# A change to a kernel

A Trainium2 kernel in raw Bass. Each change is traced through the code before it is run; then its result is given, and at the end why.

## The inputs

The reference program's inputs, by name, type and shape:

~~~text
x: float32 [32, 64, 128]
ctx_512: float32 [32, 64, 64]
itok_BxS2xS_0_7: int32 [32, 64, 64]
L0_attn_W_dkv: float32 [128, 32]
L0_attn_W_uk: float32 [32, 512]
L0_attn_W_uv: float32 [32, 512]
L0_attn_W_dq: float32 [128, 64]
L0_attn_W_uq: float32 [64, 512]
L0_attn_W_qr: float32 [64, 256]
L0_attn_W_kr: float32 [128, 32]
L0_attn_W_out: float32 [512, 128]
L0_attn_idx_wq: float32 [128, 256]
L0_attn_idx_wk: float32 [128, 64]
L0_attn_idx_w: float32 [4]
L0_attn_raw_delta: float32 [16]
L0_xattn_proj_in: float32 [8, 256, 128]
L0_xattn_proj_out: float32 [8, 128, 256]
L0_ffn_router_w: float32 [8, 128]
L0_ffn_router_b: float32 [8]
L0_ffn_w1: float32 [8, 1024, 128]
L0_ffn_b1: float32 [8, 1024]
L0_ffn_w2: float32 [8, 128, 512]
L0_ffn_b2: float32 [8, 128]
L1_attn_in_proj_w: float32 [512, 128]
L1_attn_conv_w: float32 [256, 4]
L1_attn_conv_b: float32 [256]
L1_attn_x_proj_w: float32 [40, 256]
L1_attn_dt_proj_w: float32 [256, 8]
L1_attn_dt_proj_b: float32 [256]
L1_attn_A_log: float32 [256, 16]
L1_attn_D: float32 [256]
L1_attn_conv_wb: float32 [256, 4]
L1_attn_conv_bb: float32 [256]
L1_attn_x_proj_wb: float32 [40, 256]
L1_attn_dt_proj_wb: float32 [256, 8]
L1_attn_dt_proj_bb: float32 [256]
L1_attn_A_b_log: float32 [256, 16]
L1_attn_D_b: float32 [256]
L1_attn_out_proj_w: float32 [128, 256]
L1_xattn_ln1_g: float32 [128]
L1_xattn_ln1_b: float32 [128]
L1_xattn_ln2_g: float32 [128]
L1_xattn_ln2_b: float32 [128]
L1_xattn_a1_wq: float32 [16, 128, 32]
L1_xattn_a1_wk: float32 [16, 128, 32]
L1_xattn_a1_wv: float32 [16, 128, 32]
L1_xattn_a1_li1_w: float32 [512, 128]
L1_xattn_a1_li1_b: float32 [128]
L1_xattn_a1_lnx_g: float32 [128]
L1_xattn_a1_lnx_b: float32 [128]
L1_xattn_a1_lny_g: float32 [128]
L1_xattn_a1_lny_b: float32 [128]
L1_xattn_a1_ln3_g: float32 [128]
L1_xattn_a1_ln3_b: float32 [128]
L1_xattn_a1_li2_w: float32 [128, 512]
L1_xattn_a1_li2_b: float32 [512]
L1_xattn_a1_li3_w: float32 [512, 128]
L1_xattn_a1_li3_b: float32 [128]
L1_xattn_a2_wq: float32 [16, 128, 32]
L1_xattn_a2_wk: float32 [16, 64, 32]
L1_xattn_a2_wv: float32 [16, 64, 32]
L1_xattn_a2_li1_w: float32 [512, 128]
L1_xattn_a2_li1_b: float32 [128]
L1_xattn_a2_lnx_g: float32 [128]
L1_xattn_a2_lnx_b: float32 [128]
L1_xattn_a2_lny_g: float32 [64]
L1_xattn_a2_lny_b: float32 [64]
L1_xattn_a2_ln3_g: float32 [128]
L1_xattn_a2_ln3_b: float32 [128]
L1_xattn_a2_li2_w: float32 [128, 512]
L1_xattn_a2_li2_b: float32 [512]
L1_xattn_a2_li3_w: float32 [512, 128]
L1_xattn_a2_li3_b: float32 [128]
L1_ffn_g_info: float32 [12, 2, 128]
L1_ffn_W_qkv: float32 [128, 384]
L1_ffn_W_proj: float32 [128, 128]
L1_ffn_b_proj: float32 [128]
~~~

## The kernel

This version passes the check below. Parts that the changes do not touch are left out, as marked.

~~~python
from contextlib import ExitStack, contextmanager
import numpy as np
import concourse.bass as bass
from concourse import mybir
F32 = mybir.dt.float32
BF16 = mybir.dt.bfloat16
I32 = mybir.dt.int32
ALU = mybir.AluOpType
ACT = mybir.ActivationFunctionType
AX = mybir.AxisListType.X
P = 128
SEQ = 64
NSEQ = 32
TOK = SEQ * NSEQ
CH = 512
NCH = TOK // CH
BCH = CH // SEQ
PAIR = 2 * SEQ
NPAIR = CH // PAIR
BIG = float(2.0 ** 100)
EXPERTS = 8
STATE = 16
REG = 5
def rope_tables():
    half = 16
# ... lines 26 to 133 left out
def pack(parts):
    where, at = {}, 0
# ... lines 136 to 139 left out
    whole = np.zeros((P, at), np.float32)
    for name, a in parts.items():
        rows, c, shape = where[name]
        whole[:rows, c:c + int(np.prod(shape))] = a.reshape(rows, -1)
    return whole, where
class Core:
    def __init__(self, nc, ctx):
        self.nc, self.ctx, self.sems, self.w = nc, ctx, [], {}
    def keep(self, name, shape, dt=F32):
        return self.ctx.enter_context(self.nc.sbuf_tensor(name, shape, dt))
    def sem(self, name):
        s = self.stage_ctx.enter_context(self.nc.semaphore(name))
        self.sems.append(s)
        return s
# ... lines 154 to 163 left out
class Count:
    def __init__(self, eng, sem):
        self.eng, self.sem, self.n = eng, sem, 0
    def __call__(self, ins):
        self.n += 1
        ins.then_inc(self.sem, 1)
        self.eng.wait_ge(self.sem, self.n)
def groups(ap, k=SEQ):
    return ap.rearrange("p (g k) -> p g k", k=k)
def spread(ap, n):
    return ap.unsqueeze(2).to_broadcast([ap.shape[0], ap.shape[1], n])
def layer_norm(k, tag, outs, src=None, total=None, rows=P, halves=2):
# ... lines 176 to 178 left out
    summed, centered, squared, meaned, rooted, chain = (k.sem(f"{tag}_{s}") for s in (
        "summed", "centered", "squared", "meaned", "rooted", "chain"))
    with ExitStack() as ctx:
# ... lines 182 to 186 left out
        cut = lambda t, h: t[0:rows, h * n:(h + 1) * n]
# ... lines 188 to 190 left out
        def _(pe):
            for h in range(halves):
                if total:
                    pe.wait_ge(summed, h + 1)
                nc.tensor.matmul(cps(h), center[0:rows], cut(z, h), start=True, stop=True).then_inc(centered, 1)
            for h in range(halves):
                pe.wait_ge(squared, h + 1)
                nc.tensor.matmul(vps(h), mean[0:rows], cut(sq, h), start=True, stop=True).then_inc(meaned, 1)
        @block.scalar
        def _(act):
            for h in range(halves):
                act.wait_ge(centered, h + 1)
                nc.scalar.activation(cut(sq, h), cps(h), ACT.Square).then_inc(squared, 1)
            for h in range(halves):
                act.wait_ge(meaned, h + 1)
                nc.scalar.activation(cut(rstd, h), vps(h), ACT.Ln, bias=w["eps"][0:rows]).then_inc(rooted, 1)
                act.wait_ge(rooted, 2 * h + 1)
                nc.scalar.activation(cut(rstd, h), cut(rstd, h), ACT.Exp, scale=-0.5).then_inc(rooted, 1)
        @block.vector
        def _(dve):
            link = Count(dve, chain)
            for h in range(halves if total else 0):
                parts = total["parts"]
                for i, part in enumerate(parts):
                    dst = cut(z, h)
                    first = cut(total["psum"], h) if i == 0 else dst
                    if i == 0 and total.get("bias") is not None:
                        ins = nc.vector.scalar_tensor_tensor(dst, first, total["bias"], cut(part, h), ALU.add, ALU.add)
                    else:
                        ins = nc.vector.tensor_tensor(dst, first, cut(part, h), ALU.add)
                    if i + 1 < len(parts):
                        link(ins)
                ins.then_inc(summed, 1)
            for h in range(halves):
                dve.wait_ge(rooted, 2 * h + 2)
                for dst, gain, shift in outs:
                    if gain is None:
                        nc.vector.tensor_tensor(cut(dst, h), cps(h), cut(rstd, h), ALU.mult)
                    else:
                        link(nc.vector.scalar_tensor_tensor(cut(tmp, h), cps(h), gain, cut(rstd, h), ALU.mult, ALU.mult))
# ... lines 231 to 393 stand in the diff
    with nc.Block() as block:
        @block.sync
        def _(sp):
            for name, _ in PACKS:
                sp.dma_start(k.packs[name][:, :], aps[name]).then_inc(loaded, 16)
            sp.wait_ge(loaded, 16 * len(PACKS))
    for name, _ in PACKS:
        for part, (rows, at, shape) in where[name].items():
            n = int(np.prod(shape))
            ap = k.packs[name][0:rows, at:at + n]
            if len(shape) == 2:
                ap = ap.rearrange("p (a b) -> p a b", b=shape[1])
            if len(shape) == 3:
                ap = ap.rearrange("p (a b c) -> p a b c", b=shape[1], c=shape[2])
            k.w[part] = ap
def setup(k):
    nc, w = k.nc, k.w
    wq = k.keep("wq0", [64, 8, 96])
    wvo = k.keep("wvo0", [P, 2, P])
    rope = k.keep("rope", [64, SEQ])
    decay = k.keep("decay", [P, 2, 2, STATE])
    guide = k.keep("guide", [P, 2])
    foldb = k.keep("foldb", [96, 32], BF16)
    k.w.update(wq0=wq, wvo0=wvo, rope=rope, decay=decay, guide=guide, foldb=foldb)
    s_pe, s_act, s_dve = k.sem("setup_pe"), k.sem("setup_act"), k.sem("setup_dve")
    with nc.sbuf_tensor("turn", [64, 8], F32) as turn, nc.sbuf_tensor("unit", [P, 4], F32) as unit, \
            nc.sbuf_tensor("ropet", [64, SEQ], F32) as ropet, nc.Block() as block:
# ... lines 421 to 428 left out
            ins.then_inc(s_pe, 1)
            pe.wait_ge(s_act, 1)
            nc.tensor.matmul(k.ps[2][:, 0:1], w["heads8"], unit[:, 0:1], start=True, stop=True).then_inc(s_pe, 1)
        @block.scalar
        def _(act):
            link = Count(act, s_act)
            link(nc.scalar.activation(unit[:, 0:1], w["qg"], ACT.Square))
            act.wait_ge(s_pe, 2)
            link(nc.scalar.activation(unit[:, 1:2], k.ps[2][:, 0:1], ACT.Ln))
            link(nc.scalar.activation(unit[:, 2:3], unit[:, 1:2], ACT.Exp, scale=-0.5))
            for d in range(2):
                link(nc.scalar.activation(decay[:, d], w[f"alog{d}"], ACT.Exp))
            link(nc.scalar.activation(turn[:, 0:1], w["delta"], ACT.Exp, scale=-1.0))
            nc.scalar.activation(wq[:, :, 64:96], k.ps[0][0:64, 0:256].rearrange("p (h c) -> p h c", h=8), ACT.Copy)
            link(nc.scalar.activation(wvo[:, :, :], k.ps[1][:, 0:256].rearrange("p (t c) -> p t c", t=2), ACT.Copy))
            act.wait_ge(s_dve, 3)
            link(nc.scalar.activation(turn[:, 4:5], turn[:, 3:4], ACT.Sin))
            link(nc.scalar.activation(turn[:, 5:6], turn[:, 2:3], ACT.Sin, scale=3.141592))
        @block.vector
        def _(dve):
            link = Count(dve, s_dve)
            dve.wait_ge(s_act, 6)
# ... lines 451 to 457 stand in the diff
            link(nc.vector.tensor_copy(wq[:, :, 0:64], w["qr4"]))
            dve.wait_ge(s_act, 9)
            link(nc.vector.tensor_tensor(turn[:, 6:7], turn[:, 5:6], turn[:, 5:6], ALU.mult))
            link(nc.vector.tensor_scalar(turn[:, 7:8], turn[:, 6:7], -2.0, 1.0, ALU.mult, ALU.add))
            link(nc.vector.tensor_scalar(ropet[:, :], w["ropeU"], turn[:, 7:8], None, ALU.mult))
            link(nc.vector.scalar_tensor_tensor(rope[:, :], w["ropeW"], turn[:, 4:5], ropet[:, :], ALU.mult, ALU.add))
def attn0(k):
    nc, w, X = k.nc, k.w, k.X
    with ExitStack() as ctx:
        sb = lambda n, s: ctx.enter_context(nc.sbuf_tensor(f"a0_{n}", s, F32))
        lat, Q, K, V, O = sb("lat", [64, CH]), sb("q", [96, 4, BCH, 2, SEQ]), sb("k", [96, CH]), sb("v", [P, NPAIR, 32]), sb("o", [P, 2, CH])
        with nc.sbuf_tensor("a0_soft", [64, 2, CH], F32) as soft, nc.sbuf_tensor("a0_kr", [64, CH], F32) as kr:
            raw, latd, bounded, logd, turned, vdone, folded = (k.sem(f"a0_{s}") for s in (
                "raw", "latd", "bounded", "logd", "turned", "vdone", "folded"))
            chain, achain = k.sem("a0_chain"), k.sem("a0_achain")
            table = w["rope"][:, :].unsqueeze(1).to_broadcast([64, BCH, SEQ])
            bank = lambda i: k.ps[i % 4]
            with nc.Block() as block:
                @block.tensor
                def _(pe):
                    nc.tensor.matmul(k.ps[4][0:64, :], w["wdq"], X[:, :], start=True, stop=True).then_inc(latd, 1)
                    nc.tensor.matmul(bank(0)[0:96, :], w["wkv"], X[:, :], start=True, stop=True).then_inc(raw, 1)
                    for p in range(NPAIR):
                        ins = nc.tensor.matmul(k.ps[5][:, 32 * p:32 * p + 32], X[:, p * PAIR:(p + 1) * PAIR], w["wkv"][:, 64:96],
# ... lines 482 to 484 left out
                    for h in range(8):
                        if h >= 3:
                            pe.wait_ge(turned, h - 2)
                        nc.tensor.matmul(bank(h + 1)[0:96, :], w["wq0"][:, h, :], lat[:, :], start=True, stop=True).then_inc(raw, 1)
                    pe.wait_ge(turned, 1)
                    nc.tensor.matmul(k.ps[6][0:64, :], w["fold64"], kr[:, :], start=True, stop=True).then_inc(folded, 1)
                @block.scalar
                def _(act):
                    act.wait_ge(latd, 1)
                    nc.scalar.activation(lat[:, :], k.ps[4][0:64, :], ACT.Copy).then_inc(latd, 1)
                    link = Count(act, achain)
                    for i in range(9):
                        dst = groups(K[64:96, :]) if i == 0 else Q[64:96, (i - 1) // 2, :, (i - 1) % 2, :]
# ... lines 498 to 500 left out
                        nc.scalar.activation(soft[:, i % 2, :], soft[:, i % 2, :], ACT.Ln, bias=1.0).then_inc(logd, 1)
# ... lines 502 to 506 left out
                def _(dve):
                    link = Count(dve, chain)
                    def bound(i):
                        dve.wait_ge(raw, i + 1)
                        nc.vector.tensor_scalar(soft[:, i % 2, :], bank(i)[0:64, :], 40.0, None, ALU.min).then_inc(bounded, 1)
                    bound(0)
                    for i in range(9):
# ... lines 514 to 517 left out
                        dst = groups(kr[:, :]) if i == 0 else Q[0:64, (i - 1) // 2, :, (i - 1) % 2, :]
                        ins = nc.vector.tensor_tensor(dst, groups(soft[:, i % 2, :]), table, ALU.mult)
                        ins.then_inc(turned, 1)
                        dve.wait_ge(turned, i + 1)
        attention(k, "a0a", Q, K, V, float(96 ** -0.5), True, O)
        done = k.sem("a0_out")
# ... lines 524 to 529 left out
def moe(k):
    nc, w, X = k.nc, k.w, k.X
    sent, picked, gated, gates_sb, hidden, scaled = (k.sem(f"moe_{s}") for s in (
        "sent", "picked", "gated", "gates_sb", "hidden", "scaled"))
    NT = 2 * EXPERTS
    with ExitStack() as ctx:
        sb = lambda n, s, dt=F32: ctx.enter_context(nc.sbuf_tensor(f"moe_{n}", s, dt))
# ... lines 537 to 546 left out
        def _(pe):
            def hide(i):
                if i >= 4:
                    pe.wait_ge(scaled, i - 3)
                nc.tensor.matmul(k.ps[i % 4][:, :], w["pin"][:, i * P:(i + 1) * P], X[:, :], start=True, stop=True).then_inc(hidden, 1)
            hide(0)
            hide(1)
            for e in range(EXPERTS):
# ... lines 555 to 557 left out
                for s in range(2):
                    rows = slice(64 * s, 64 * s + 64)
# ... lines 560 to 569 left out
        def _(act):
            for e in range(EXPERTS):
                act.wait_ge(gated, e + 1)
                b = 4 + 2 * (e % 2)
                dst = gate[:, e, :].rearrange("p (n s q) -> p s n q", s=2, q=SEQ)
# ... lines 575 to 578 left out
        def _(dve):
            dve.wait_ge(sent, 32)
            for e in range(EXPERTS):
                nc.vector.scalar_tensor_tensor(mine[:, e, :], pick[:, :], float(e), weight[:, :], ALU.is_equal,
                                               ALU.mult).then_inc(picked, 1)
            for i in range(NT):
                dve.wait_ge(hidden, i + 1)
                dve.wait_ge(gates_sb, i // 2 + 1)
                nc.vector.scalar_tensor_tensor(H[:, i % 4, :], k.ps[i % 4][:, :], 0.0, gate[:, i // 2, :], ALU.max,
                                               ALU.mult).then_inc(scaled, 1)
    layer_norm(k, "moen", [(X, None, None)], total={"z": k.Z, "psum": k.ps[7], "parts": [X]})
def ffn(k):
    nc, w, X = k.nc, k.w, k.X
    T = CH // P
    with ExitStack() as ctx:
        sb = lambda n, s, dt=F32: ctx.enter_context(nc.sbuf_tensor(f"ffn_{n}", s, dt))
        L, hot, eq, hot2 = (sb(n, [P, T, EXPERTS]) for n in ("l", "hot", "eq", "hot2"))
        best, second, pr, ex = (sb(n, [P, T]) for n in ("best", "second", "pr", "ex"))
        G = sb("g", [P, EXPERTS, T])
        gate, S, H, O, acc = (sb("gate", [P, EXPERTS, CH]), sb("s", [P, 2, CH]), sb("h", [P, 2, 4, CH]), sb("o", [P, 2, CH]),
                              sb("acc", [P, CH]))
        logits, chain, raised, chosen, gated, gates_sb = (k.sem(f"ffn_{s}") for s in (
            "logits", "chain", "raised", "chosen", "gated", "gates_sb"))
        with nc.Block() as block:
# ... lines 603 to 616 left out
            def _(act):
                act.wait_ge(chain, 13)
                nc.scalar.activation(ex[:, :], ex[:, :], ACT.Exp).then_inc(raised, 1)
                for e in range(EXPERTS):
                    act.wait_ge(gated, e + 1)
                    nc.scalar.activation(gate[:, e, :], k.ps[1 + e % 2][:, :], ACT.Copy).then_inc(gates_sb, 1)
            @block.vector
            def _(dve):
# ... lines 625 to 646 left out
                tt(G[:, :, :].rearrange("p e t -> p t e"), hot[:, :, :], hot2[:, :, :], ALU.add).then_inc(chosen, 1)
        up, silud, hidden, down, weighed, summed = (k.sem(f"ffn_{s}") for s in (
            "up", "silud", "hidden", "down", "weighed", "summed"))
        with nc.Block() as block:
            @block.tensor
            def _(pe):
# ... lines 653 to 659 left out
                for e in range(EXPERTS):
                    for f in range(4):
# ... lines 662 to 664 left out
                        for half in range(2):
                            at = e * 1024 + (4 * half + f) * P
# ... lines 667 to 681 left out
            def _(dve):
                def weigh(e):
                    dve.wait_ge(down, e + 1)
                    if e >= 2:
                        dve.wait_ge(summed, e - 1)
                    nc.vector.scalar_tensor_tensor(O[:, e % 2, :], k.ps[4 + e % 2][:, :], w["b2"][:, e:e + 1], gate[:, e, :],
                                                   ALU.add, ALU.mult).then_inc(weighed, 1)
                for e in range(EXPERTS):
                    if e >= 2:
                        dve.wait_ge(down, e - 1)
                    for f in range(4):
                        i = 4 * e + f
                        dve.wait_ge(silud, i + 1)
                        nc.vector.scalar_tensor_tensor(H[:, e % 2, f, :], k.ps[2 + i % 2][:, :], w["b1"][:, e, 4 + f:5 + f],
                                                       S[:, i % 2, :], ALU.add, ALU.mult).then_inc(hidden, 1)
# ... lines 697 to 700 left out
            def _(pool):
                for e in range(EXPERTS):
# ... lines 703 to 705 left out
                    else:
                        pool.wait_ge(summed, e)
                        nc.gpsimd.tensor_tensor(acc[:, :], acc[:, :], O[:, e % 2, :], ALU.add).then_inc(summed, 1)
        layer_norm(k, "ffnn", [(X, None, None)], total={"z": k.Z, "psum": acc, "parts": [X]})
def mamba(k):
    nc, w, X = k.nc, k.w, k.X
    with ExitStack() as ctx:
        sb = lambda n, s, dt=F32: ctx.enter_context(nc.sbuf_tensor(f"mb_{n}", s, dt))
        U, ZS = sb("u", [P, 2, 2, CH]), sb("zs", [P, 2, 2, CH])
        back = lambda ap: groups(ap)[:, :, ::-1]
        turned, cleared, inx, inz, padded, convd, chain, actd = (k.sem(f"mb_{s}") for s in (
            "turned", "cleared", "inx", "inz", "padded", "convd", "chain", "actd"))
        with nc.sbuf_tensor("mb_xr", [P, CH], F32) as XR, nc.sbuf_tensor("mb_pad", [P, 4, BCH, SEQ + 3], F32) as pad, \
                nc.sbuf_tensor("mb_conv", [P, 2, CH], F32) as conv, nc.Block() as block:
            @block.tensor
            def _(pe):
                for i in range(4):
                    d, t = divmod(i, 2)
                    if i == 2:
                        pe.wait_ge(turned, 1)
                    src = XR if d else X
                    nc.tensor.matmul(k.ps[i][:, :], w["inT"][:, t * P:(t + 1) * P], src[:, :], start=True, stop=True).then_inc(inx, 1)
# ... lines 728 to 733 left out
            def _(act):
                for i in range(4):
                    act.wait_ge(inx, i + 1)
                    nc.scalar.activation(pad[:, i, :, 3:], groups(k.ps[i][:, :]), ACT.Copy).then_inc(padded, 1)
                for i in range(4):
                    d, t = divmod(i, 2)
                    act.wait_ge(inz, i + 1)
                    nc.scalar.activation(ZS[:, d, t, :], k.ps[4 + i][:, :], ACT.Silu)
                for i in range(4):
                    d, t = divmod(i, 2)
                    act.wait_ge(convd, i + 1)
                    nc.scalar.activation(U[:, d, t, :], conv[:, i % 2, :], ACT.Silu, bias=w[f"convb{d}"][:, t:t + 1]).then_inc(actd, 1)
                nc.scalar.preload_act_table_set("natural_log_exp_and_others")
            @block.vector
            def _(dve):
                link = Count(dve, chain)
                nc.vector.tensor_copy(groups(XR[:, :]), back(X[:, :])).then_inc(turned, 1)
                dve.wait_ge(cleared, 1)
                for i in range(4):
                    d, t = divmod(i, 2)
                    dve.wait_ge(padded, i + 1)
                    if i >= 2:
                        dve.wait_ge(actd, i - 1)
                    cw, dst = w[f"convw{d}"], groups(conv[:, i % 2, :])
                    link(nc.vector.tensor_scalar(dst, pad[:, i, :, 0:SEQ], cw[:, t, 0:1], None, ALU.mult))
                    for j in range(1, 4):
                        ins = nc.vector.scalar_tensor_tensor(dst, pad[:, i, :, j:j + SEQ], cw[:, t, j:j + 1], dst, ALU.mult, ALU.add)
                        if j < 3:
                            link(ins)
# ... lines 763 to 769 stand in the diff
            def _(pe):
                for d in range(2):
                    for t in range(2):
                        ins = nc.tensor.matmul(k.ps[d][0:104, :], w[f"xproj{d}"][:, t, :], U[:, d, t, :], start=t == 0, stop=t == 1)
                    ins.then_inc(xproj, 1)
                for d in range(2):
                    pe.wait_ge(cut, d + 1)
                    for t in range(2):
                        nc.tensor.matmul(k.ps[2 + 2 * d + t][:, :], w[f"dtw{d}"][96:104, t * P:(t + 1) * P], low[96:104, d, :],
                                         start=True, stop=True, tile_position=(96, 0)).then_inc(rates, 1)
            @block.scalar
            def _(act):
                for d in range(2):
                    act.wait_ge(xproj, d + 1)
                    nc.scalar.activation(low[96:104, d, :], k.ps[d][96:104, :], ACT.Copy).then_inc(cut, 1)
                link = Count(act, achain)
                for i in range(4):
                    d, t = divmod(i, 2)
                    act.wait_ge(rated, i + 1)
                    link(nc.scalar.activation(DT[:, d, t, :], DT[:, d, t, :], ACT.Exp))
                    nc.scalar.activation(DT[:, d, t, :], DT[:, d, t, :], ACT.Ln, bias=1.0).then_inc(soft, 1)
            @block.vector
            def _(dve):
                link = Count(dve, bchain)
                for d in range(2):
                    dve.wait_ge(xproj, d + 1)
                    link(nc.vector.tensor_copy(BC[:, d, :], k.ps[d][0:96, :]))
                    link(nc.vector.tensor_tensor(low[0:96, d, :], k.ps[d][0:96, :], BC[:, d, :], ALU.subtract))
                    nc.vector.tensor_copy(BC[32:64, d, :], low[32:64, d, :])
                    link(nc.vector.tensor_copy(mid[64:96, d, :], low[64:96, d, :]))
                    nc.vector.tensor_tensor(BC[64:96, d, :], low[64:96, d, :], mid[64:96, d, :], ALU.subtract)
                    for t in range(2):
                        i = 2 * d + t
                        dve.wait_ge(rates, i + 1)
                        nc.vector.tensor_scalar(DT[:, d, t, :], k.ps[2 + i][:, :], w[f"dtb{d}"][:, t:t + 1], 40.0, ALU.add,
                                                ALU.min).then_inc(rated, 1)
                for i in range(4):
                    d, t = divmod(i, 2)
# ... lines 808 to 842 stand in the diff
                    d, n = divmod(i, STATE)
                    act.wait_ge(ins_rep, i + 1)
                    if i >= 2:
                        act.wait_ge(fed_in, i - 1)
                    nc.scalar.activation(bR[:, i % 2, :], k.ps[i % 2][:, :], ACT.Copy).then_inc(in_sb, 1)
                    if i >= 2:
                        act.wait_ge(ran, i - 1)
                    for t in range(2):
                        ins = nc.scalar.activation(dA[:, i % 2, t * CH:(t + 1) * CH], DT[:, d, t, :], ACT.Exp,
                                                   scale=w["decay"][:, d, t, n:n + 1])
                    ins.then_inc(decayed, 1)
            @block.gpsimd
            def _(pool):
                for i in range(NI):
                    d, n = divmod(i, STATE)
                    pool.wait_ge(in_sb, i + 1)
                    if i >= 2:
# ... lines 860 to 872 stand in the diff
                    dve.wait_ge(ran, i + 1)
                    dve.wait_ge(outs_rep, i + 1)
                    if i >= 2:
                        dve.wait_ge(added, i - 1)
                    nc.vector.tensor_tensor(hC[:, i % 2, :].rearrange("p (t c) -> p t c", t=2),
                                            st[:, :].rearrange("p (t c) -> p t c", t=2),
                                            k.ps[2 + i % 2][:, :].unsqueeze(1).to_broadcast([P, 2, CH]), ALU.mult).then_inc(read, 1)
        skipped, gatedy, outd, dchain = (k.sem(f"mb_{s}") for s in ("skipped", "gatedy", "outd", "dchain"))
        with nc.Block() as block:
            @block.vector
            def _(dve):
                for i in range(4):
                    d, t = divmod(i, 2)
                    nc.vector.scalar_tensor_tensor(DU[:, d, t, :], U[:, d, t, :], w[f"dskip{d}"][:, t:t + 1], k.ps[4 + i][:, :],
                                                   ALU.mult, ALU.add).then_inc(skipped, 1)
                link = Count(dve, dchain)
                dve.wait_ge(outd, 1)
                link(nc.vector.tensor_tensor(k.Z[:, :], k.ps[0][:, :], X[:, :], ALU.add))
                dve.wait_ge(outd, 2)
                link(nc.vector.tensor_tensor(groups(k.Z[:, :]), groups(k.Z[:, :]), back(k.ps[1][:, :]), ALU.add))
            @block.gpsimd
            def _(pool):
                for i in range(4):
                    d, t = divmod(i, 2)
                    pool.wait_ge(skipped, i + 1)
                    nc.gpsimd.tensor_tensor(DU[:, d, t, :], DU[:, d, t, :], ZS[:, d, t, :], ALU.mult).then_inc(gatedy, 1)
# ... lines 899 to 907 left out
def project(k, tag, jobs):
    nc = k.nc
    done, by_act, by_dve = (k.sem(f"{tag}_{s}") for s in ("done", "by_act", "by_dve"))
    bank = lambda i, dst: k.ps[i % 8][:dst.shape[0], 0:dst.shape[1]]
    with nc.Block() as block:
# ... lines 913 to 921 left out
        def _(act):
            for i in range(0, len(jobs), 2):
                act.wait_ge(done, i + 1)
                nc.scalar.activation(jobs[i][0], bank(i, jobs[i][0]), ACT.Copy).then_inc(by_act, 1)
        @block.vector
        def _(dve):
            for i in range(1, len(jobs), 2):
                dve.wait_ge(done, i + 1)
                nc.vector.tensor_copy(jobs[i][0], bank(i, jobs[i][0])).then_inc(by_dve, 1)
def mha(k, m, tag, x, xn, yn, yrows, masked, xo, parts, outs):
    nc, w = k.nc, k.w
    y = lambda t: t[0:yrows]
    with ExitStack() as ctx:
        sb = lambda n, s: ctx.enter_context(nc.sbuf_tensor(f"{tag}_{n}", s, F32))
        O = sb("o", [P, 4, CH])
        with nc.sbuf_tensor(f"{tag}_q", [P, 4, CH], F32) as Q, nc.sbuf_tensor(f"{tag}_k", [P, 4, CH], F32) as K, \
                nc.sbuf_tensor(f"{tag}_v", [P, NPAIR, 512], F32) as V:
# ... lines 939 to 948 left out
    with nc.sbuf_tensor(f"{tag}_hn", [P, CH], F32) as hn, nc.sbuf_tensor(f"{tag}_h", [P, 4, CH], F32) as H:
        layer_norm(k, f"{tag}_n3", [(hn, w[m + "ln3_g"], w[m + "ln3_b"])],
                   total={"z": xo, "psum": k.ps[7], "bias": w[m + "li1_b"], "parts": [x]})
        up, gelud = k.sem(f"{tag}_up"), k.sem(f"{tag}_gelud")
# ... lines 953 to 967 left out
def cross(k):
    nc, w, X = k.nc, k.w, k.X
    with ExitStack() as ctx:
        sb = lambda n, s: ctx.enter_context(nc.sbuf_tensor(f"ca_{n}", s, F32))
        x1, x3, xn, yn, xo, context = (sb(n, [P, CH]) for n in ("x1", "x3", "xn", "yn", "xo", "context"))
        sent = k.sem("ca_sent")
# ... lines 974 to 984 left out
def similarity(k):
    nc, w, X = k.nc, k.w, k.X
    names = ("queried", "squared", "summed", "rooted", "aligned", "similar", "kept")
    queried, squared, summed, rooted, aligned, similar, kept = (k.sem(f"si_{s}") for s in names)
    cols = bass.ds(k.chunk * CH, CH)
    with nc.sbuf_tensor("si_sq", [P, CH], F32) as sq, nc.sbuf_tensor("si_r", [P, CH], F32) as root, nc.Block() as block:
        @block.tensor
        def _(pe):
            nc.tensor.matmul(k.ps[0][:, :], w["qnat"], X[:, :], start=True, stop=True).then_inc(queried, 1)
# ... lines 994 to 998 left out
        def _(act):
# ... lines 1000 to 1004 left out
            nc.scalar.activation(root[:, :], root[:, :], ACT.Exp, scale=-0.5).then_inc(rooted, 1)
        @block.sync
        def _(sp):
            sp.dma_start(k.final[:, cols], X[:, :]).then_inc(kept, 16)
            sp.wait_ge(kept, 16)
        @block.vector
        def _(dve):
            dve.wait_ge(rooted, 2)
            nc.vector.tensor_tensor(root[:, :], root[:, :], k.ps[0][:, :], ALU.mult).then_inc(aligned, 1)
            dve.wait_ge(similar, 1)
            nc.vector.tensor_copy(k.sim[:, cols], k.ps[2][0:2, :])
def last(k):
# ... lines 1017 to 1019 left out
    with k.stage():
        chain, cleared = k.sem("cl_chain"), k.sem("cl_cleared")
        with nc.sbuf_tensor("cl_span", [2, 4], F32) as span, nc.Block() as block:
# ... lines 1023 to 1037 left out
    with nc.Fori(0, NCH) as chunk:
        with k.stage():
            cols = bass.ds(chunk * CH, CH)
            with ExitStack() as ctx:
                sb = lambda n, s: ctx.enter_context(nc.sbuf_tensor(f"la_{n}", s, F32))
                O, X, Z = sb("o", [P, 4, CH]), k.X, k.Z
                qm, km = sb("qm", [2, CH]), sb("km", [2, CH])
                with nc.sbuf_tensor("la_q", [P, 4, CH], F32) as Q, nc.sbuf_tensor("la_k", [P, 4, CH], F32) as K, \
                        nc.sbuf_tensor("la_v", [P, NPAIR, 512], F32) as V:
                    fetched, mchain = k.sem("la_fetched"), k.sem("la_mchain")
                    with nc.Block() as block:
                        @block.sync
                        def _(sp):
                            sp.dma_start(X[:, :], k.final[:, cols]).then_inc(fetched, 16)
# ... lines 1052 to 1065 left out
                    with nc.Block() as block:
                        @block.vector
                        def _(dve):
                            for j in range(4):
                                rows = slice(32 * j, 32 * j + 32)
                                src = Q[rows, :, :].rearrange("p t (b q) -> p t b q", q=SEQ)[:, :, :, 0:REG]
# ... lines 1072 to 1080 left out
            stored = k.sem("stored")
            with nc.Block() as block:
                @block.sync
                def _(sp):
                    sp.dma_start(k.aps["out"][:, cols], k.X[:, :]).then_inc(stored, 16)
                    sp.wait_ge(stored, 16)
STAGES = [attn0, moe, ffn, mamba, cross, similarity]
def build(nc, where, aps, upto=99):
    with ExitStack() as ctx:
        k = Core(nc, ctx)
        psum = ctx.enter_context(nc.psum_tensor("psum", [P, 8, 512], F32))
        k.ps_all = psum
        k.ps = [psum[:, i, :] for i in range(8)]
# ... lines 1094 to 1098 left out
        k.X, k.Z = k.keep("X", [P, CH]), k.keep("Z", [P, CH])
        k.final = nc.dram_tensor("between", (P, TOK), F32, kind="Internal").ap()
        k.sim = k.keep("sim", [2, TOK])
        with nc.Fori(0, NCH) as chunk:
            k.chunk = chunk
            with k.stage():
                sent = k.sem("x_sent")
                with nc.Block() as block:
                    @block.sync
                    def _(sp):
                        sp.dma_start(k.X[:, :], aps["xT"][:, bass.ds(chunk * CH, CH)]).then_inc(sent, 16)
# ... lines 1110 to 1116 left out
            if upto < 6:
                with k.stage():
                    stored = k.sem("x_stored")
# ... lines 1120 to 1135 left out
    for n, src in (("gatew", a["ctx_512"]), ("pick", a["itok_BxS2xS_0_7"])):
# ... lines 1137 to 1145 left out
~~~

## The check

Each version is built for the chip and then run in the instruction-level simulator with its race detector on. The run must end, and the outputs must be finite and agree with the reference within bounds. A version can fail by a data race, a semaphore race, a deadlock, NaN or inf, wrong values, a read of memory that it has not written, or a refusal by the build. The simulator fills memory that was never written with NaN and refuses most reads of bytes that still belong to an earlier tile.

## Change 1, to the kernel above

~~~diff
--- before.py
+++ after.py
@@ -231,163 +231,170 @@
                         link(nc.vector.tensor_scalar(cut(dst, h), cut(tmp, h), shift, None, ALU.add))
 def attention(k, tag, q, key, v, scale, narrow, out, masked=False, regs=None):
     nc, w = k.nc, k.w
-    G = 8 if narrow else 16
-    NX = 2 if regs is not None else 0
+    G = 8
+    W = G * SEQ
+    X = PAIR if regs is not None else 0
     NT = 2 if narrow else 4
+    PARTS = 1 if narrow else 2
+    NI = NPAIR * PARTS
+    extra = lambda i: X and i % PARTS == 0
     scored, lowered, expd, maskd, normed, turned, turned_sb, mixed, mixed_sb, chain = (k.sem(f"{tag}_{s}") for s in (
         "scored", "lowered", "expd", "maskd", "normed", "turned", "turned_sb", "mixed", "mixed_sb", "chain"))
     with ExitStack() as ctx:
         sb = lambda n, s: ctx.enter_context(nc.sbuf_tensor(f"{tag}_{n}", s, F32))
-        prob = sb("prob", [P, 2, (G + NX) * SEQ])
-        kept = sb("kept", [P, 2, G * SEQ]) if masked else prob
-        probT = sb("probT", [P, 2, (G + NX) * SEQ])
-        top = sb("top", [P, 2, G + NX])
-        whole = sb("whole", [P, 2, G + NX])
+        prob = sb("prob", [P, 2, W + X])
+        kept = sb("kept", [P, 2, W]) if masked else prob
+        probT = sb("probT", [P, 2, W])
+        extraT = sb("extraT", [P, 2, X]) if X else None
+        top = sb("top", [P, 2, G + X // SEQ])
+        whole = sb("whole", [P, 2, G + X // SEQ])
         block = ctx.enter_context(nc.Block())
-        def score_views(p):
-            if narrow:
-                return [(groups(k.ps[p % 2][:, 0:512]), 0)]
-            views = [(k.ps_all[:, 0:4, 0:256].rearrange("p n (g k) -> p n g k", k=SEQ), 0)]
-            if NX:
-                views.append((groups(k.ps[0][:, 256:256 + NX * SEQ]), G))
-            return views
-        def turn_bank(p, c):
-            if narrow:
-                return k.ps[2 + p % 2][:, c * P:(c + 1) * P]
-            if c == 8:
-                return k.ps[1][:, 256:384]
-            return k.ps[4 + c // 4][:, c % 4 * P:(c % 4 + 1) * P]
+        def scores_of(i):
+            return k.ps[i % 2][:, 0:W] if narrow else k.ps_all[:, 2 * (i % 2):2 * (i % 2) + 2, 0:256]
+        extra_scores, extra_turned = k.ps[0][:, 256:256 + X], k.ps[1][:, 256:256 + X]
+        turn_bank = lambda i: k.ps[(2 if narrow else 4) + i % 2]
         def mix(p, b):
-            base = (4 if narrow else 6) + b
             n = NT * SEQ
-            return k.ps[base][:, p % 2 * n:(p % 2 + 1) * n].rearrange("p (t q) -> p t q", t=NT)
+            return k.ps[(4 if narrow else 6) + b][:, p % 2 * n:(p % 2 + 1) * n].rearrange("p (t q) -> p t q", t=NT)
         @block.tensor
         def _(pe):
-            def score(p):
-                if narrow and p >= 2:
-                    pe.wait_ge(lowered, p - 1)
-                if not narrow and p >= 1:
-                    pe.wait_ge(lowered, p)
+            def score(i):
+                p, part = divmod(i, PARTS)
+                if i >= 2:
+                    pe.wait_ge(lowered, i - 1)
                 for b in range(2):
                     tok = slice(p * PAIR + b * SEQ, p * PAIR + (b + 1) * SEQ)
                     if narrow:
                         for hp in range(4):
-                            ins = nc.tensor.matmul(k.ps[p % 2][:, hp * P + b * SEQ:hp * P + (b + 1) * SEQ],
-                                                   q[:, hp, 2 * p + b].rearrange("r h q -> r (h q)"), key[:, tok], start=True, stop=True)
+                            ins = nc.tensor.matmul(k.ps[i % 2][:, hp * P + b * SEQ:hp * P + (b + 1) * SEQ],
+                                                   q[:, hp, 2 * p + b].rearrange("r h q -> r (h q)"), key[:, tok],
+                                                   start=True, stop=True)
                         continue
                     for t in range(4):
-                        for j in range(4):
+                        for j in range(2 * part, 2 * part + 2):
                             at = (t // 2) * P + b * SEQ
-                            ins = nc.tensor.matmul(k.ps[j][t % 2 * 64:t % 2 * 64 + 64, at:at + SEQ],
+                            ins = nc.tensor.matmul(k.ps[2 * part + j % 2][t % 2 * 64:t % 2 * 64 + 64, at:at + SEQ],
                                                    q[32 * j:32 * j + 32, t, tok], key[32 * j:32 * j + 32, t, tok],
                                                    start=True, stop=True)
-                        if NX:
-                            ins = nc.tensor.matmul(k.ps[0][32 * t:32 * t + 32, 256 + b * SEQ:256 + (b + 1) * SEQ],
+                        if extra(i):
+                            ins = nc.tensor.matmul(extra_scores[32 * t:32 * t + 32, b * SEQ:(b + 1) * SEQ],
                                                    regs[:, t, 2 * p + b, :], key[:, t, tok], start=True, stop=True)
                 ins.then_inc(scored, 1)
-            score(0)
-            for p in range(NPAIR):
-                if p + 1 < NPAIR:
-                    score(p + 1)
-                pe.wait_ge(normed, p + 1)
-                if p >= (2 if narrow else 1):
-                    pe.wait_ge(turned_sb, p - 1 if narrow else p)
-                for c in range((G + NX) // 2):
-                    src = prob if c >= G // 2 else kept
-                    ins = nc.tensor.transpose(turn_bank(p, c), src[:, p % 2, c * P:(c + 1) * P], w["ident"])
+            def turn(i):
+                pe.wait_ge(normed, i + 1)
+                if i >= 2:
+                    pe.wait_ge(turned_sb, i - 1)
+                for c in range(4):
+                    ins = nc.tensor.transpose(turn_bank(i)[:, c * P:(c + 1) * P], kept[:, i % 2, c * P:(c + 1) * P], w["ident"])
+                if extra(i):
+                    ins = nc.tensor.transpose(extra_turned, prob[:, i % 2, W:], w["ident"])
                 ins.then_inc(turned, 1)
-                pe.wait_ge(turned_sb, p + 1)
-                if p >= 2:
+            def weigh(i):
+                p, part = divmod(i, PARTS)
+                pe.wait_ge(turned_sb, i + 1)
+                if p >= 2 and part == 0:
                     pe.wait_ge(mixed_sb, p - 1)
                 for b in range(2):
                     rows = slice(b * SEQ, (b + 1) * SEQ)
                     for t in range(NT):
-                        for j in range(4):
+                        for j in range(4) if narrow else range(2 * part, 2 * part + 2):
                             h = 4 * t + j
                             if narrow:
                                 vh, c, half = v[rows, p, :], h // 2, h % 2
                             else:
-                                vh, c, half = v[rows, p, 32 * h:32 * h + 32], 2 * j + t // 2, t % 2
+                                vh, c, half = v[rows, p, 32 * h:32 * h + 32], 2 * (j % 2) + t // 2, t % 2
                             at = c * P + half * SEQ
                             o = mix(p, b)[32 * j:32 * j + 32, t, :]
-                            ins = nc.tensor.matmul(o, vh, probT[rows, p % 2, at:at + SEQ], start=True, stop=not NX,
+                            ins = nc.tensor.matmul(o, vh, probT[rows, i % 2, at:at + SEQ], start=True, stop=not X,
                                                    tile_position=(b * SEQ, 32 * j))
-                            if NX:
-                                at = 8 * P + 32 * t + REG * j
-                                ins = nc.tensor.matmul(o[:, 0:REG], vh, probT[rows, p % 2, at:at + REG], start=False,
+                            if X:
+                                at = 32 * t + REG * j
+                                ins = nc.tensor.matmul(o[:, 0:REG], vh, extraT[rows, p % 2, at:at + REG], start=False,
                                                        stop=True, tile_position=(b * SEQ, 32 * j))
                 ins.then_inc(mixed, 1)
+            score(0)
+            score(1)
+            for i in range(NI):
+                turn(i)
+                if i + 2 < NI:
+                    score(i + 2)
+                weigh(i)
         @block.vector
         def _(dve):
             link = Count(dve, chain)
-            def lower(p):
-                dve.wait_ge(scored, p + 1)
-                if p >= 2:
-                    dve.wait_ge(turned, p - 1)
-                for view, g0 in score_views(p):
-                    n = G if g0 == 0 else NX
-                    dst = top[:, p % 2, g0:g0 + n]
-                    if len(view.shape) == 4:
-                        dst = dst.rearrange("p (n g) -> p n g", n=4)
-                    ins = nc.vector.tensor_reduce(dst, view, AX, ALU.max)
+            def lower(i):
+                dve.wait_ge(scored, i + 1)
+                if i >= 2:
+                    dve.wait_ge(turned, i - 1)
+                    if masked:
+                        dve.wait_ge(maskd, i - 1)
+                n = 1 if narrow else 2
+                four = lambda a: a.rearrange("p (n g k) -> p n g k", n=n, k=SEQ)
+                src = four(scores_of(i)) if narrow else scores_of(i).rearrange("p n (g k) -> p n g k", k=SEQ)
+                tops = top[:, i % 2, 0:G].rearrange("p (n g) -> p n g", n=n)
+                ins = nc.vector.tensor_reduce(tops, src, AX, ALU.max)
+                if extra(i):
+                    ins = nc.vector.tensor_reduce(top[:, i % 2, G:], groups(extra_scores), AX, ALU.max)
                 link(ins)
-                for view, g0 in score_views(p):
-                    n = G if g0 == 0 else NX
-                    if len(view.shape) == 4:
-                        for j in range(4):
-                            ins = nc.vector.tensor_tensor(groups(prob[:, p % 2, j * 256:(j + 1) * 256]), view[:, j],
-                                                          spread(top[:, p % 2, 4 * j:4 * j + 4], SEQ), ALU.subtract)
-                    else:
-                        ins = nc.vector.tensor_tensor(groups(prob[:, p % 2, g0 * SEQ:(g0 + n) * SEQ]), view,
-                                                      spread(top[:, p % 2, g0:g0 + n], SEQ), ALU.subtract)
+                ins = nc.vector.tensor_tensor(four(prob[:, i % 2, 0:W]), src,
+                                              tops.unsqueeze(3).to_broadcast([P, n, G // n, SEQ]), ALU.subtract)
+                if extra(i):
+                    ins = nc.vector.tensor_tensor(groups(prob[:, i % 2, W:]), groups(extra_scores),
+                                                  spread(top[:, i % 2, G:], SEQ), ALU.subtract)
                 ins.then_inc(lowered, 1)
-            def norm(p):
-                dve.wait_ge(expd, p + 1)
-                link(nc.vector.tensor_reduce(whole[:, p % 2, :], groups(prob[:, p % 2, :]), AX, ALU.add))
-                link(nc.vector.reciprocal(whole[:, p % 2, :], whole[:, p % 2, :]))
-                if NX:
-                    link(nc.vector.tensor_scalar(whole[:, p % 2, 0:G], whole[:, p % 2, 0:G], w["regscale"], None, ALU.mult))
-                    link(nc.vector.tensor_scalar(whole[:, p % 2, G:], whole[:, p % 2, G:], 0.5, None, ALU.mult))
+            def norm(i):
+                n = W + (X if extra(i) else 0)
+                g = n // SEQ
+                dve.wait_ge(expd, i + 1)
+                link(nc.vector.tensor_reduce(whole[:, i % 2, 0:g], groups(prob[:, i % 2, 0:n]), AX, ALU.add))
+                link(nc.vector.reciprocal(whole[:, i % 2, 0:g], whole[:, i % 2, 0:g]))
+                if X:
+                    ins = nc.vector.tensor_scalar(whole[:, i % 2, 0:G], whole[:, i % 2, 0:G], w["regscale"], None, ALU.mult)
+                    if extra(i):
+                        ins = nc.vector.tensor_scalar(whole[:, i % 2, G:], whole[:, i % 2, G:], 0.5, None, ALU.mult)
+                    link(ins)
                 if masked:
-                    dve.wait_ge(maskd, p + 1)
-                nc.vector.tensor_tensor(groups(kept[:, p % 2, :]), groups(kept[:, p % 2, :]),
-                                        spread(whole[:, p % 2, :], SEQ), ALU.mult).then_inc(normed, 1)
+                    dve.wait_ge(maskd, i + 1)
+                nc.vector.tensor_tensor(groups(kept[:, i % 2, 0:n]), groups(kept[:, i % 2, 0:n]),
+                                        spread(whole[:, i % 2, 0:g], SEQ), ALU.mult).then_inc(normed, 1)
             lower(0)
-            for p in range(NPAIR):
-                if p + 1 < NPAIR:
-                    lower(p + 1)
-                norm(p)
+            for i in range(NI):
+                if i + 1 < NI:
+                    lower(i + 1)
+                norm(i)
         @block.gpsimd
         def _(pool):
-            for p in range(NPAIR if masked else 0):
-                pool.wait_ge(expd, p + 1)
-                if p >= 2:
-                    pool.wait_ge(turned, p - 1)
-                nc.gpsimd.tensor_tensor(groups(kept[:, p % 2, :]), groups(prob[:, p % 2, :]),
+            for i in range(NI if masked else 0):
+                pool.wait_ge(expd, i + 1)
+                if i >= 2:
+                    pool.wait_ge(turned, i - 1)
+                nc.gpsimd.tensor_tensor(groups(kept[:, i % 2, :]), groups(prob[:, i % 2, :]),
                                         w["later"].unsqueeze(1).to_broadcast([P, G, SEQ]), ALU.mult).then_inc(maskd, 1)
+        def output(p, act):
+            act.wait_ge(mixed, (p + 1) * PARTS)
+            for b in range(2):
+                ins = nc.scalar.activation(out[:, :, p * PAIR + b * SEQ:p * PAIR + (b + 1) * SEQ], mix(p, b), ACT.Copy)
+            ins.then_inc(mixed_sb, 1)
         @block.scalar
         def _(act):
-            def exp(p):
-                act.wait_ge(lowered, p + 1)
-                nc.scalar.activation(prob[:, p % 2, :], prob[:, p % 2, :], ACT.Exp, scale=scale).then_inc(expd, 1)
+            def exp(i):
+                n = W + (X if extra(i) else 0)
+                act.wait_ge(lowered, i + 1)
+                nc.scalar.activation(prob[:, i % 2, 0:n], prob[:, i % 2, 0:n], ACT.Exp, scale=scale).then_inc(expd, 1)
             exp(0)
-            for p in range(NPAIR):
-                if p + 1 < NPAIR:
-                    exp(p + 1)
-                act.wait_ge(turned, p + 1)
-                if p >= 2:
-                    act.wait_ge(mixed, p - 1)
-                if narrow:
-                    nc.scalar.activation(probT[:, p % 2, :], k.ps[2 + p % 2][:, 0:512], ACT.Copy).then_inc(turned_sb, 1)
-                else:
-                    if NX:
-                        nc.scalar.activation(probT[:, p % 2, 8 * P:], k.ps[1][:, 256:384], ACT.Copy)
-                    nc.scalar.activation(probT[:, p % 2, 0:8 * P].rearrange("p (n c) -> p n c", n=2),
-                                         k.ps_all[:, 4:6, :], ACT.Copy).then_inc(turned_sb, 1)
-                act.wait_ge(mixed, p + 1)
-                for b in range(2):
-                    ins = nc.scalar.activation(out[:, :, p * PAIR + b * SEQ:p * PAIR + (b + 1) * SEQ], mix(p, b), ACT.Copy)
-                ins.then_inc(mixed_sb, 1)
+            for i in range(NI):
+                p, part = divmod(i, PARTS)
+                if i + 1 < NI:
+                    exp(i + 1)
+                act.wait_ge(turned, i + 1)
+                if i >= 2:
+                    act.wait_ge(mixed, i - 1)
+                if extra(i):
+                    nc.scalar.activation(extraT[:, p % 2, :], extra_turned, ACT.Copy)
+                nc.scalar.activation(probT[:, i % 2, :], turn_bank(i)[:, :], ACT.Copy).then_inc(turned_sb, 1)
+                if i >= 1 and (i - 1) % PARTS == PARTS - 1:
+                    output((i - 1) // PARTS, act)
+            output(NPAIR - 1, act)
 def load(k, aps, where):
     nc = k.nc
     loaded = k.sem("loaded")
@@ -451,7 +458,7 @@
             link(nc.vector.tensor_scalar(turn[:, 1:2], turn[:, 0:1], 1.0, None, ALU.add))
             link(nc.vector.reciprocal(turn[:, 2:3], turn[:, 1:2]))
             link(nc.vector.tensor_scalar(turn[:, 3:4], turn[:, 2:3], 2 * 3.141592, -3.141592, ALU.mult, ALU.add))
-            link(nc.vector.tensor_scalar(decay[:, :], decay[:, :], -1.0, None, ALU.mult))
+            link(nc.vector.tensor_scalar(decay[:, :], decay[:, :], -1.0, -1e-20, ALU.mult, ALU.min))
             link(nc.vector.scalar_tensor_tensor(guide[:, 0:1], w["qg"], 1.0 / 16, unit[:, 2:3], ALU.mult, ALU.mult))
             link(nc.vector.tensor_copy(guide[:, 1:2], guide[:, 0:1]))
             link(nc.vector.tensor_copy(foldb[:, :], w["fold"]))
@@ -763,7 +770,7 @@
                     ins.then_inc(convd, 1)
         DT, DU = sb("dt", [P, 2, 2, CH]), sb("du", [P, 2, 2, CH])
         BC = sb("bc", [96, 2, CH], BF16)
-        xproj, cut, rates, rated, soft, fed = (k.sem(f"mb_{s}") for s in ("xproj", "cut", "rates", "rated", "soft", "fed"))
+        xproj, cut, rates, rated, soft = (k.sem(f"mb_{s}") for s in ("xproj", "cut", "rates", "rated", "soft"))
         bchain, achain = k.sem("mb_bchain"), k.sem("mb_achain")
         with nc.sbuf_tensor("mb_low", [104, 2, CH], F32) as low, nc.sbuf_tensor("mb_mid", [96, 2, CH], BF16) as mid, nc.Block() as block:
             @block.tensor
@@ -808,35 +815,44 @@
                     dve.wait_ge(soft, i + 1)
                     link(nc.vector.scalar_tensor_tensor(DT[:, d, t, :], k.ps[2 + i][:, :], w[f"dtb{d}"][:, t:t + 1], DT[:, d, t, :],
                                                         ALU.add, ALU.max))
-                    nc.vector.tensor_tensor(DU[:, d, t, :], DT[:, d, t, :], U[:, d, t, :], ALU.mult).then_inc(fed, 1)
+                    link(nc.vector.tensor_tensor(DU[:, d, t, :], DT[:, d, t, :], U[:, d, t, :], ALU.mult))
+                    nc.vector.memset(DT[:, d, t, ::SEQ], BIG)
         NI = 2 * STATE
-        ins_rep, outs_rep, in_sb, decayed, started, fed_in, ran, read, added = (k.sem(f"mb_{s}") for s in (
-            "ins_rep", "outs_rep", "in_sb", "decayed", "started", "fed_in", "ran", "read", "added"))
+        ins_rep, outs_rep, in_sb, decayed, fed_in, ran, read, added = (k.sem(f"mb_{s}") for s in (
+            "ins_rep", "outs_rep", "in_sb", "decayed", "fed_in", "ran", "read", "added"))
         with nc.sbuf_tensor("mb_da", [P, 2, 2 * CH], F32) as dA, nc.sbuf_tensor("mb_dbu", [P, 2, 2 * CH], F32) as dBu, \
                 nc.sbuf_tensor("mb_st", [P, 2 * CH], F32) as st, nc.sbuf_tensor("mb_hc", [P, 2, 2 * CH], F32) as hC, \
                 nc.sbuf_tensor("mb_br", [P, 2, CH], F32) as bR, nc.Block() as block:
             @block.tensor
             def _(pe):
-                def replicate(i):
+                def rep_in(i):
                     d, n = divmod(i, STATE)
                     if i >= 2:
                         pe.wait_ge(in_sb, i - 1)
                     nc.tensor.matmul(k.ps[i % 2][:, :], w["foldb"][:, n:n + 1].to_broadcast([96, P]), BC[:, d, :], start=True,
                                      stop=True).then_inc(ins_rep, 1)
+                def rep_out(i):
+                    d, n = divmod(i, STATE)
                     if i >= 2:
                         pe.wait_ge(read, i - 1)
                     nc.tensor.matmul(k.ps[2 + i % 2][:, :], w["foldb"][:, 16 + n:17 + n].to_broadcast([96, P]), BC[:, d, :],
                                      start=True, stop=True).then_inc(outs_rep, 1)
-                replicate(0)
-                for i in range(NI):
+                def add(i):
                     d, n = divmod(i, STATE)
-                    if i + 1 < NI:
-                        replicate(i + 1)
                     pe.wait_ge(read, i + 1)
                     for t in range(2):
                         ins = nc.tensor.matmul(k.ps[4 + 2 * d + t][:, :], w["ident"], hC[:, i % 2, t * CH:(t + 1) * CH],
                                                start=n == 0, stop=n == STATE - 1)
                     ins.then_inc(added, 1)
+                for i in range(2):
+                    rep_in(i)
+                    rep_out(i)
+                for i in range(NI):
+                    if i + 2 < NI:
+                        rep_in(i + 2)
+                    if i + 2 < NI:
+                        rep_out(i + 2)
+                    add(i)
             @block.scalar
             def _(act):
                 for i in range(NI):
@@ -860,13 +876,11 @@
                         pool.wait_ge(ran, i - 1)
                     nc.gpsimd.tensor_tensor(dBu[:, i % 2, :].rearrange("p (t c) -> p t c", t=2), DU[:, d],
                                             bR[:, i % 2, :].unsqueeze(1).to_broadcast([P, 2, CH]), ALU.mult).then_inc(fed_in, 1)
-                    pool.wait_ge(decayed, i + 1)
-                    nc.gpsimd.memset(dA[:, i % 2, ::SEQ], 0.0).then_inc(started, 1)
             @block.vector
             def _(dve):
                 for i in range(NI):
                     dve.wait_ge(fed_in, i + 1)
-                    dve.wait_ge(started, i + 1)
+                    dve.wait_ge(decayed, i + 1)
                     if i >= 1:
                         dve.wait_ge(read, i)
                     nc.vector.tensor_tensor_scan(st[:, :], dA[:, i % 2, :], dBu[:, i % 2, :], 0.0, ALU.mult, ALU.add).then_inc(ran, 1)
~~~

### Trace

1. Hunks in order.
- `attention` buffers: G = 8; NI = 4 (narrow) or 8 (wide, PARTS = 2); `prob`, `kept`, `probT`, `top` and `whole` shrink; `extraT` is new.
- Views: wide `scores_of(i)` reads banks 2(i%2), 2(i%2)+1, columns 0:256; `extra_scores` is bank 0, 256:384; `extra_turned` is bank 1, 256:384; `turn_bank` is bank 4+i%2 (wide) or 2+i%2 (narrow).
- PE: split into `score`, `turn`, `weigh`, ordered turn(i), score(i+2), weigh(i).
- DVE: `lower` gains a `maskd` wait; `norm` has a variable width.
- Pool and ACT: reindexed by i; `output(p)` is delayed.
- `setup`: `decay` is clamped to at most -1e-20.
- `mamba`: `fed` and `started` go; a `memset` puts BIG into `DT[..., ::SEQ]`; PE is reordered; the Pool memset of `dA` goes; the scan waits on `decayed`.

2. Wide score banks. The write bank is `2 * part + j % 2` and the read starts at `2 * (i % 2)`. With PARTS = 2, part = i%2, so they agree: i=0 uses j=0,1 and banks 0,1; i=7 uses j=2,3 and banks 2,3. Each j is a row tile with its own bank. score(i) waits `lowered >= i-1`, so lower(i-2) has left the same banks. In `weigh`, `c = 2*(j%2) + t//2` picks column block c of `probT`, where bank j%2 fills 256 columns and t//2 picks 128 of them; `half = t%2` matches the partition half of the scores. Indices hold.

3. `extra_scores`, bank 0, even i only. Writer score(i) waits for lower(i-2), the previous reader; its `lowered` increment sits on the last subtract, the extra one. The matmuls use `start=True` and never accumulate. Closed by `pe.wait_ge(lowered, i - 1)`.

4. `extra_turned`, bank 1. Is it touched while another engine uses bank 1? turn(0) waits `normed >= 1`, after lower(0) and lower(1) on DVE. lower(2) needs `scored >= 3`, from score(2), which follows turn(0) on PE, and the Trainium skill, "TensorE: Matmul & The Clock Gate", states that matmuls complete in program order. So DVE and the transpose do not overlap.

5. The ACT read of the same region: `nc.scalar.activation(extraT[:, p % 2, :], extra_turned, ACT.Copy)` at i=0 waits only `turned >= 1` on the PE side. PE goes from turn(0) straight to score(2), whose only wait is `lowered >= 1`, already met. score(2) has part 0 and writes `k.ps[2*0 + j%2]`, that is bank 1 for j=1, columns 0:256, all 128 partitions. ACT reads bank 1, columns 256:384, all partitions. PE first waits `turned_sb >= 1` in weigh(0), after score(2). Nothing orders the matmul writes against the ACT read. lower(2) on DVE then reads bank 1 under `scored >= 3`, `turned >= 1`, also unordered with that copy. The Trainium skill, "PSUM — Partial Sum Buffer", states that two engines on one bank and quadrant collide even at disjoint columns. This recurs at i = 0, 2, 4 when `regs` is given.

6. Was this pairing present in the passing code? Old order: score(p+1), wait `normed`, transposes including `k.ps[1][:, 256:384]`, wait `turned_sb >= p+1`, mix, then score(p+2). The ACT copy of bank 1 ended before score(p+2), so PE against ACT was ordered. But old lower(p+1) read banks 0:4 waiting `scored >= p+2` and `turned >= p`; DVE order was lower(p+1), norm(p), so it preceded transpose p. lower(p+2) needed score(p+2), after `turned_sb`. The old code kept bank 1 exclusive; the new order drops that. The call that passes `regs` lies in omitted lines of `last`, but `regscale` and REG show the path exists.

7. Mix banks, wide, banks 6 and 7. `output(p)` runs in ACT trip i = 2p+2, after the `probT` copy that raises `turned_sb` to 2p+3. weigh(2p+2) waits `turned_sb >= 2p+3` and `mixed_sb >= p` (pair p+1, minus one, when p+1 >= 2). For p=0: weigh(2) has pair 1, no `mixed_sb` wait, and writes banks 6,7 columns 256:512 right after `turned_sb = 3`, while output(0) reads banks 6,7 columns 0:256. Old code: ACT output(p) came before the `probT` copy of p+1 on the same queue, and PE mix(p+1) waited `turned_sb >= p+2`, raised by that later ACT instruction, so the read was ordered first. Now output(p) follows the increment, and the order is lost.

8. Narrow case, reached first in `attn0`: `attention(k, "a0a", ..., True, O)`. PARTS = 1, so `(i-1) % 1 == 0` always. ACT trip 1: copy `probT` from bank 3, `turned_sb = 2`, then output(0) under `mixed >= 1` reads banks 4,5 columns 0:128. PE weigh(1) waits `turned_sb >= 2`, has p=1 so no `mixed_sb` wait, and writes banks 4,5 columns 128:256, quadrants j=0..3. Both are released by the same increment. weigh(2) waits `mixed_sb >= 1` (output(0) only) while output(1) runs; weigh(3) waits `mixed_sb >= 2` while output(2) runs. Bytes are disjoint, banks and quadrants are shared, and the two streams start together on every trip from 1 to 3. This is an unordered PE write and ACT read of one bank, on printed lines.

9. Deadlock in attention? ACT trip i starts with exp(i+1), needing lower(i+1), needing score(i+1), issued after turn(i-1), and `turned >= i`. turn(i) needs norm(i), after lower(i+1) on DVE, and `turned_sb >= i-1`. score(i+1) needs `lowered >= i`. output needs `mixed >= i` from weigh(i-1), which needs `turned_sb >= i`, already raised. Final `mixed` = NI = NPAIR·PARTS. Masked: lower(i) needs `maskd >= i-1`, from Pool i-2, needing `expd >= i-1`. No cycle.

10. SBUF reuse. `probT` slot i%2 is rewritten under `mixed >= i-1`. `extraT` slot p%2 is rewritten at i=4 under `mixed >= 3`, after weigh(0) and weigh(1). `prob` is rewritten under `turned >= i-1` and `maskd`. For odd i with X, n = 512 and `whole[..., G:]` is not read. `norm` on `kept[..., 0:n]` with n = 640 needs `kept = prob`, which holds when `regs` comes unmasked, as before.

11. Mamba values. `DT` at sequence starts is 2^100, written after the linked `DU` product. exp(2^100 · decay) with decay ≤ -1e-20 has an argument below -1e10, finite while |decay| < 2^28, and gives 0, replacing the memset of `dA`. `::SEQ` over CH gives 8 starts per half, matching 16 over 2·CH. The memset is read in the next block.

12. Mamba order. The scan waits `decayed >= i+1`; ACT rewrites `dA` under `ran >= i-1`. rep_in(i+2) waits `in_sb >= i+1`, rep_out(i+2) waits `read >= i+1`, add(i) waits the same. `read` i+1 needs `added >= i-1` from add(i-2), issued earlier. For i=30, 31 only `add` runs. No cycle and no shared bank between engines.

13. Forecast. Indices, values and counts hold, and no deadlock appears. Step 8 is met first: in `attn0`, `output(p)` on ACT reads banks 4 and 5 while weigh(p+1) writes them, with nothing between. Steps 5 and 7 repeat this in the wide calls. A pass would need the detector to judge by bytes alone, since all these accesses use disjoint columns; the check names bank conflicts among races, so a data race is forecast.

Verdict before the run: it fails with a data race (chance of passing: 30 in 100).

### Result

The version failed with a data race.

~~~text
PsumBankConflict: PSUM bank conflict (core 0): PE WRITE(psum) and the earlier Activation READ(psum) both use PSUM bank 4, partitions 0-31, and nothing orders them: the earlier instruction is Activation instruction #46 and engine PE is only synchronized with Activation instructions through #45.
Prior Instruction I-569 : ACT Activation wait:S[a0a_mixed]>=1 out=[dt.float32@a0_o_set:[[1024, 128], [512, 2], [1, 64]]] in=[dt.float32@psum_set+2048:[[4096, 128], [1, 128]], 0, 1, 0] func=ActivationFunctionType.Copy 
Current Instruction I-446 :  PE Matmult wait:S[a0a_turned_sb]>=2 out=[dt.float32@psum_set+2176:[[4096, 32], [1, 64]]] in=[dt.float32@a0a_probT_set+512:[[1024, 64], [1, 64]], dt.float32@a0_v_set+32:[[128, 64], [1, 32]]] start_tensor_calc=True stop_tensor_calc=True tile_size=(64, 32) tile_position=(0, 0) 
~~~

## Trying a fix

Step 8 found this fault: Activation #46 is `output(0)` (I-569, `a0a_mixed` >= 1), and I-446 is `weigh(1)` after `a0a_turned_sb` >= 2, on bank 4. `weigh` must wait for the preceding pair's `output`, which also cures step 7. Step 5's slip goes by moving `extra_turned` to bank 3.

~~~diff
--- before.py
+++ after.py
@@ -252,5 +252,5 @@
         def scores_of(i):
             return k.ps[i % 2][:, 0:W] if narrow else k.ps_all[:, 2 * (i % 2):2 * (i % 2) + 2, 0:256]
-        extra_scores, extra_turned = k.ps[0][:, 256:256 + X], k.ps[1][:, 256:256 + X]
+        extra_scores, extra_turned = k.ps[0][:, 256:256 + X], k.ps[3][:, 256:256 + X]
         turn_bank = lambda i: k.ps[(2 if narrow else 4) + i % 2]
         def mix(p, b):
@@ -293,6 +293,6 @@
                 p, part = divmod(i, PARTS)
                 pe.wait_ge(turned_sb, i + 1)
-                if p >= 2 and part == 0:
-                    pe.wait_ge(mixed_sb, p - 1)
+                if p >= 1 and part == 0:
+                    pe.wait_ge(mixed_sb, p)
                 for b in range(2):
                     rows = slice(b * SEQ, (b + 1) * SEQ)
~~~

`output(p-1)` needs only `mixed` >= p * PARTS, from earlier `weigh` calls, so the stronger wait closes no cycle. For bank 3 and even i, `normed` >= i+1 follows lower(i+1), and score(i+3) follows weigh(i), which waits for the ACT copy; both sides are ordered without another wait. No count or space changes. The left risk is a second fault in the wide or `mamba` paths that the run never reached; a pass is likely. Chance of passing: 87 in 100.

The patched version passed the check.

The run confirms both hunks together, in the simulator and not on a chip. The patch cures the fault; `weigh(p)` gives up its overlap with `output(p-1)`. The bank 3 hunk was not tested alone. "`weigh` must wait": narrow calls also leave banks 6 and 7 free. "needs only `mixed`": in ACT order `output(p-1)` also follows a `probT` copy, whose `turned` comes from an earlier `turn`, so there is still no cycle. "No count": the wait rises from `p - 1` to `p`.

## Why change 1 failed

The rule comes from the Trainium skill, "PSUM — Partial Sum Buffer": two engines on one bank and quadrant collide even at disjoint columns. The same `mix` stood in the original kernel, where output(p) preceded the `probT` copy that raised `turned_sb` to p+2; delaying `output` removed that protection.

On a chip the results are at risk too: by that page an overlap raises `PSUM_COLLISION` and the reader mostly gets wrong data.

The trace in hindsight. Step 8 decided it. Its clause that both streams are released by the same increment is loose: output(0) waits for `mixed >= 1` and only follows the `probT` copy in ACT order. One clause of step 13 is false: the check's text does not name bank conflicts among races; only the message shows that the detector counts them.

The result settles step 13's doubt: the message names a bank and partitions 0-31, so the detector does not judge PSUM by bytes alone. The faults of steps 5 and 7 were not reached in the failing run, but the patched version closes both: `extra_turned` sits in bank 3, where each neighbouring use is already ordered, and weigh waits `mixed_sb >= p` for banks 6 and 7.

Step 1's "shrink" holds for wide calls only; in narrow calls those buffers keep their sizes. Steps 5, 6 and 10 assumed a left-out call passing `regs`, unmasked in step 10, and step 7 a left-out wide call. Step 11 took the block boundary as ordering the `memset`. The lines step 12 uses are all printed, but its "no shared bank between engines" holds only as no unordered sharing: PE writes banks 0 to 3 and ACT or DVE reads them, ordered by `ins_rep` and `outs_rep` before the reads and by `in_sb` and `read` after them.

To carry over. When a PSUM evacuation is moved behind the increment that releases the next matmuls, list the banks both sides use on each trip: column halves of one bank and quadrant are no double buffer, so they need separate banks or quadrants, or a wait that orders the matmuls after the evacuation.
